# A change to a kernel

A Trainium2 kernel in raw Bass. Each change is traced through the code before it is run; then its result is given, and at the end why.

## The inputs

The reference program's inputs, by name, type and shape:

~~~text
x: float32 [6250, 128]
src: int32 [100000]
dst: int32 [100000]
edge_attr_32: float32 [100000, 32]
edge_weight: float32 [100000]
L0_gnn_W1: float32 [128, 128]
L0_gnn_b1: float32 [128]
L0_gnn_W2: float32 [128, 1]
L0_gnn_b2: float32 [1]
L0_gnn_W4: float32 [128, 128]
L0_gnn_b4: float32 [128]
L1_gnn_W0: float32 [128, 128]
L1_gnn_b0: float32 [128]
L1_gnn_W1: float32 [128, 128]
L1_gnn_b1: float32 [128]
L1_gnn_attention: float32 [2, 4, 32]
L1_gnn_scale: float32 [2, 4, 32]
L1_gnn_offset: float32 [2, 4, 32]
L2_gnn_Wq: float32 [128, 128]
L2_gnn_bq: float32 [128]
L2_gnn_Wk: float32 [128, 128]
L2_gnn_bk: float32 [128]
L2_gnn_Wv: float32 [128, 128]
L2_gnn_bv: float32 [128]
L2_gnn_We: float32 [32, 8]
L2_gnn_be: float32 [8]
L2_gnn_Wo: float32 [128, 128]
L2_gnn_bo: float32 [128]
L2_gnn_ln1_g: float32 [128]
L2_gnn_ln1_b: float32 [128]
L2_gnn_W1: float32 [128, 512]
L2_gnn_b1: float32 [512]
L2_gnn_W2: float32 [512, 128]
L2_gnn_b2: float32 [128]
L2_gnn_ln2_g: float32 [128]
L2_gnn_ln2_b: float32 [128]
L3_gnn_W1: float32 [128, 128]
L3_gnn_a_src1: float32 [4, 32]
L3_gnn_a_dst1: float32 [4, 32]
L3_gnn_b1: float32 [128]
L3_gnn_W2: float32 [128, 128]
L3_gnn_a_src2: float32 [4, 32]
L3_gnn_a_dst2: float32 [4, 32]
L3_gnn_b2: float32 [128]
~~~

## The kernel

This version passes the check below. Parts that the changes do not touch are left out, as marked.

~~~python
import concourse.bass as bass
from concourse import mybir
from contextlib import ExitStack
F32 = mybir.dt.float32
I32 = mybir.dt.int32
BF16 = mybir.dt.bfloat16
ALU = mybir.AluOpType
ACT = mybir.ActivationFunctionType
AX = mybir.AxisListType
N = 6250
E = 100000
D = 128
P = 128
# ... lines 14 to 20 left out
KB = 7
KG = NB // KB
# ... lines 23 to 28 left out
ZS = 3
ROW = 132
ITEM = 138
TURN = {0: 0, 2: 1, 3: 2, 4: 3}
# ... lines 33 to 35 left out
GW = [256, 136, 264, 136, 136]
VO = [128, 0, 128, 0, 0]
SW = [129, 136, 144, 136, 136]
ZW = [ROW, ROW, ROW, 4, 4]
GMAX, SMAX = max(GW), max(SW)
# ... lines 41 to 45 left out
    def __init__(self, sem, start=0):
        self.sem, self.count = sem, start
# ... lines 48 to 51 left out
def build(nc, a, out):
    with ExitStack() as ctx:
        def sb(name, shape, dt=F32):
            return ctx.enter_context(nc.sbuf_tensor(name, shape, dt))
        def sem(name):
            return ctx.enter_context(nc.semaphore(name))
        def dram(name, shape, dt=F32):
            return nc.dram_tensor(name, shape, dt, kind="Internal").ap()
        table = {p: dram(f"table{p}", [NP, GW[p]]) for p in TURN}
        dst_table = [dram(f"dst_table{p}", [NP, ZW[p]]) for p in range(5)]
# ... lines 62 to 71 left out
        rows = sb("rows", [P, 2 * B * GMAX])
# ... lines 73 to 76 left out
        X = sb("X", [P, NB, D])
        aux = sb("aux", [P, NB, 136])
        src = sb("src", [P, CH + 2 * B], I32)
        cont = sb("cont", [P, CH])
        digits = sb("digits", [P, CH])
        colf = sb("colf", [P, P])
        place = sb("place", [P, 2, B], I32)
        spot = sb("spot", [P, B])
        ew = sb("ew", [P, CH])
        bias = sb("bias", [P, len(BIAS), D])
        ident = sb("ident", [P, P])
        ones = sb("ones", [P, P])
        onesb = sb("onesb", [P, P], BF16)
        bias3 = sb("bias3", [P, 2 * D], BF16)
        bias3f = sb("bias3f", [P, 2 * D], BF16)
        lncol = sb("lncol", [P, 2])
        chains = [sb(f"chain{k}", [P, P]) for k in range(2)]
        fars = [sb(f"far{k}", [P, P]) for k in range(2)]
        WA = [sb(f"WA{p}", [P, 256 if p < 3 else 136]) for p in range(5)]
        Wv = sb("Wv", [P, D])
        Wo = sb("Wo", [P, D])
        W1 = sb("W1", [P, 4 * D])
        W2 = sb("W2", [P, 4, D])
        Web = sb("Web", [P, 32])
        beb = sb("beb", [P, 8])
        b2b = sb("b2b", [P, 1])
        b1c = sb("b1c", [P, 4])
        eps = sb("eps", [P, 2])
        attr = sb("attr", [P, 2, B * 32])
        idx = sb("idx", [P, 2, B], I32)
        cg = sb("cg", [P, 2, B])
        nf = sb("nf", [P, 8 * (B + 1) + 1])
        sc = sb("sc", [P, 8 * (B + 1)])
        fm = sb("fm", [P, 8 * (B + 1)])
        mx = sb("mx", [P, 8 * (B + 1)])
        df = sb("df", [P, 8 * (B + 1)])
        wt = sb("wt", [P, 2, B])
        nidx = sb("nidx", [P, 3, NB + KB], I32)
        indeg = sb("indeg", [P, NB])
        small = sb("small", [P, 12, 56])
        fixi = sb("fixi", [P, 4], I32)
        fixr = sb("fixr", [P, SMAX])
        fixm = sb("fixm", [P, 4, 8])
        fixk = sb("fixk", [P, 16])
        zrow = sb("zrow", [P, ROW])
# ... lines 122 to 127 stand in the diff
        t1 = rows[:, o + KB * P:o + 2 * KB * P].rearrange("p (b d) -> p b d", d=P)
        t2 = rows[:, o + 2 * KB * P:o + 3 * KB * P].rearrange("p (b d) -> p b d", d=P)
        o += 3 * KB * P
        zsts = [rows[:, o + k * KB * ROW:o + (k + 1) * KB * ROW] for k in range(ZS)]
        slim_at = 4 * KB * P
        x1s = [t2, rows[:, o:o + KB * P].rearrange("p (b d) -> p b d", d=P)]
        yq = rows[:, o + KB * P:o + 2 * KB * P].rearrange("p (b d) -> p b d", d=P)
        mixed = [t1, yq]
        dflat = dstf[:, :, :, :].rearrange("p s b d -> p (s b d)")
        hT = dflat[:, 0:4 * KB * P].rearrange("p (c n) -> p c n", c=4)
        sflat = small[:, :, :].rearrange("p a b -> p (a b)")
        halves = small[:, 7, 0:KB * 6].rearrange("p (b k) -> p b k", k=6)
        spreadv = small[:, 8, 0:KB * 2].rearrange("p (b k) -> p b k", k=2)
        ntile = B * P
        LB = CH // 7
        def hot(tile, at, w):
            half = B * w // 2
            return tile[:, at:at + half].bitcast(BF16).rearrange("p (b w) -> p b w", b=B)
        def hot_turned(tile, at, w):
            half = B * w // 2
            return tile[:, at:at + half].bitcast(BF16).rearrange("p (w b) -> p w b", b=B)
        dsti = ebuf[:, 0:CH].bitcast(I32)
        dstF = ebuf[:, CH:2 * CH]
        coli = ebuf[:, 2 * CH:2 * CH + P].bitcast(I32)
        nodei = ebuf[:, 2 * CH + P:2 * CH + P + NB].bitcast(I32)
        numbers_at = 2 * B * ITEM
        numbers = hot_turned(ebuf, numbers_at, P)
        hotS = hot_turned(ebuf, numbers_at + ntile // 2, P)
        hotSH = hot_turned(ebuf, 0, NB)
        early_hotS = [hotS, hot_turned(ebuf, 2240, P)]
        early_hotSH = [hotSH, hot_turned(ebuf, 2240 + ntile // 2, NB)]
        mark = ebuf[:, numbers_at + ntile // 2:numbers_at + ntile // 2 + CH]
        ex = df
        o = numbers_at + ntile
        tmpm = ebuf[:, o:o + P]
        tmp2 = ebuf[:, o + P:o + 2 * P]
        nodef = ebuf[:, o + 256:o + 256 + NB]
        cnt = ebuf[:, o + 306:o + 306 + NB]
        base = ebuf[:, o + 356:o + 356 + NB]
        incl = ebuf[:, o + 406:o + 406 + NB]
        has = ebuf[:, o + 456:o + 456 + NB]
        scr = ebuf[:, o + 506:o + 506 + NB]
        endf = ebuf[:, o + 556:o + 556 + NB]
        highi = dflat[:, 0:CH].bitcast(I32)
        highf = dflat[:, CH:2 * CH]
# ... lines 173 to 178 left out
        dhotL = [hot_turned(rows, s * ntile // 2, P) for s in range(2)]
        dhotH = [hot_turned(rows, ntile + s * (B * NB // 2), NB) for s in range(2)]
        o = ntile + B * NB
        dlowb = rows[:, o:o + CH // 2].bitcast(BF16)
        dhighb = rows[:, o + CH // 2:o + CH].bitcast(BF16)
        o += CH
        dcnt = rows[:, o:o + NB]
        dincl = rows[:, o + 64:o + 64 + NB]
        begf = rows[:, o + 128:o + 128 + NB]
        dends = rows[:, o + 192:o + 192 + NB]
        dhas = rows[:, o + 256:o + 256 + NB]
        dscr = rows[:, o + 320:o + 320 + NB]
# ... lines 191 to 194 left out
        o = 2 * B * GMAX - 5 * D
        parts3f = [rows[:, o + k * D:o + (k + 1) * D].bitcast(BF16) for k in range(3)]
        rest3f = rows[:, o + 3 * D:o + 5 * D]
        outer = dflat[:, 512:512 + 2 * ITEM].rearrange("p (e k) -> p e k", k=ITEM)
        cslast = [outer[:, e, ITEM - 1:ITEM] for e in range(2)]
        hotL = [hot_turned(rows, s * ntile // 2, P) for s in range(2)]
        same = [hot(rows, ntile + s * ntile // 2, P) for s in range(2)]
        hotH = [hot_turned(rows, 2 * ntile + s * (B * NB // 2), NB) for s in range(2)]
        o = 2 * ntile + B * NB
        picked = rows[:, o:o + B * NB].rearrange("p (b w) -> p b w", w=NB)
        o += B * NB
        lows = [hot(msg, s * ntile // 2, P) for s in range(2)]
        hotT = [sums[:, s * ntile:(s + 1) * ntile].rearrange("p (b w) -> p b w", b=B) for s in range(2)]
        aflat = attr[:, :, :].rearrange("p s k -> p (s k)")
        endT = aflat[0:NB, 0:P]
        cell = aflat[:, 0:CH].rearrange("p (w b) -> p w b", b=16)
        payload = ebuf[:, 0:2 * B * ITEM].rearrange("p (s b k) -> p s b k", s=2, b=B)
        srows = [rows[:, k * (B + 1) * ITEM:(k + 1) * (B + 1) * ITEM].rearrange("p (b k) -> p b k", k=ITEM) for k in range(3)]
        attrT = rows[:, 3 * (B + 1) * ITEM:3 * (B + 1) * ITEM + 512]
        exqs = [rows[:, 6760 + k * 64:6760 + k * 64 + 4 * (B + 1)] for k in range(2)]
        ssums = [sums[:, 0:B * 136], sums[:, B * 136:2 * B * 136], dflat[:, 1792:1792 + B * 136]]
        psA = ctx.enter_context(nc.psum_tensor("psA", [P, 4096], F32))
        psMf = psA[:, 0:2048]
        psM = psMf.rearrange("p (a b) -> p a b", b=512)
        psT = psA[:, 2048:3072]
        psX = psA[:, 3072:4096]
        msgp = psA[:, 0:B * max(FW)]
        gated = psA[:, 2 * D:(B + 2) * D]
        exq = psA[:, B * max(FW):B * max(FW) + 8 * (B + 1)]
        chain_msg = psA[:, 0:(B + 1) * 132]
        chain_gate = rows[:, 5120:5120 + (B + 1) * 132]
        chain_exq = psA[:, 2048:2048 + 4 * (B + 1)]
        held = psA[:, 2048:2048 + B * D].rearrange("p (b d) -> p b d", d=D)
        heldS = psA[:, 0:B * ROW].rearrange("p (b d) -> p b d", d=ROW)
        seen_at = 2048
        seenf = psA[:, seen_at:seen_at + CH]
        seen = seenf.rearrange("p (w b) -> p w b", b=16)
        earlier = psA[:, seen_at + CH:seen_at + CH + P]
        nodep = psA[:, seen_at + CH + P:seen_at + CH + P + 1]
        lowg = psA[:, seen_at + CH + P + 1:seen_at + CH + P + 1 + 7 * B]
        RANKS = [(0, 10, 3072), (10, B, 3584)]
        cells = psA[:, 3968:3968 + NB]
        dcells = psM[:, 3, 0:NB]
        AR = 11
        msg_at = [j * ROW for j in range(AR)] + [1536 + j * ROW for j in range(B - AR)]
        w2p = psA[:, 2048 + B * D:2048 + B * D + D]
        mm256 = psMf[:, 0:KB * 256].rearrange("p (b d) -> p b d", d=256)
        mmX = psX[:, 0:KB * D].rearrange("p (b d) -> p b d", d=D)
        mmO = psMf[:, 0:KB * D].rearrange("p (b d) -> p b d", d=D)
        mmH = psMf[:, 0:KB * D].rearrange("p (b d) -> p b d", d=D)
        mmA = psMf[:, KB * D:KB * (D + 8)].rearrange("p (b d) -> p b d", d=8)
        loaded_first = sem("loaded_first")
        loaded = sem("loaded")
        dst_in = sem("dst_in")
        src_in = sem("src_in")
# ... lines 250 to 255 stand in the diff
        dbase_asked = sem("dbase_asked")
        dbase_sums = sem("dbase_sums")
        attr_ready = sem("attr_ready")
        sort_open = sem("sort_open")
        payload_ready = sem("payload_ready")
        held_copied = sem("held_copied")
        ones_ready = sem("ones_ready")
        keys_in = sem("keys_in")
        sorted_landed = [sem(f"sorted_landed{k}") for k in range(3)]
        sorted_used = sem("sorted_used")
        pass_saved = [sem(f"pass_saved{k}") for k in range(3)]
        front_step = sem("front_step")
        gates_ready = sem("gates_ready")
        states_turned = sem("states_turned")
        weighed = sem("weighed")
        tail_scaled = sem("tail_scaled")
        zeroed = sem("zeroed")
        slim_zeroed = sem("slim_zeroed")
        zero_tile = sem("zero_tile")
        pool_const = sem("pool_const")
        consts = sem("consts")
        ends_ready = sem("ends_ready")
        endsT_ready = sem("endsT_ready")
        ends_copied = sem("ends_copied")
        ends_saved = sem("ends_saved")
        diag_ready = sem("diag_ready")
        diag_done = sem("diag_done")
        chains_ready = sem("chains_ready")
        first_ready = sem("first_ready")
        first_end = sem("first_end")
        index_ready = sem("index_ready")
        fix1_ready = sem("fix1_ready")
        keys_ready = sem("keys_ready")
        lowT_done = sem("lowT_done")
        lowT_copied = sem("lowT_copied")
        low_saved = sem("low_saved")
        hist_ready = sem("hist_ready")
        hist_used = sem("hist_used")
        base_asked = sem("base_asked")
        base_sums = sem("base_sums")
        base_ready = sem("base_ready")
        place_ready = sem("place_ready")
        sort_out = [sem(f"sort_out{s}") for s in range(2)]
        built = sem("built")
        prefix_done = sem("prefix_done")
# ... lines 301 to 318 left out
        dve_step = sem("dve_step")
# ... lines 320 to 367 left out
        n_mm = sem("n_mm")
# ... lines 369 to 373 left out
        tab_saved = sem("tab_saved")
        dtab_saved = sem("dtab_saved")
        scattered = [sem(f"scattered{k}") for k in range(ZS)]
# ... lines 377 to 383 left out
        def zslot(ph, g):
            if ph < 3:
                return zsts[g % ZS]
            return dflat[:, slim_at + g % ZS * KB * 4:slim_at + (g % ZS + 1) * KB * 4]
# ... lines 388 to 390 left out
        def scattered_at(ph, g):
            turns = -(-(KG - g % ZS) // ZS)
            return 16 * KB * (ph * turns + g // ZS + 1)
# ... lines 394 to 400 left out
        def _(sp):
# ... lines 402 to 478 left out
            for ph in range(6):
                if ph < 5:
                    for g in range(KG if ph else 0):
                        sp.wait_ge(n_stage, KG * ph + g + 1)
                        if ph != 1:
                            sp.dma_start(table[ph].rearrange("(b p) w -> p b w", p=P)[:, grp(g), :],
                                         stage[:, 0:KB * GW[ph]].rearrange("p (b w) -> p b w", b=KB)).then_inc(tab_saved, 16)
                        sp.dma_start(dst_table[ph].rearrange("(b p) w -> p b w", p=P)[:, grp(g), :],
                                     zslot(ph, g)[:, 0:KB * ZW[ph]].rearrange("p (b w) -> p b w", b=KB)).then_inc(dtab_saved, 16)
# ... lines 488 to 508 left out
                for g in range(KG - ZS, KG):
                    sp.wait_ge(scattered[g % ZS], scattered_at(ph, g))
                if ph == 0:
                    sp.wait_ge(diag_done, 1)
                if ZW[ph] == 4:
                    sp.dma_start(dflat[:, 0:CH * 4], view.rearrange("p c d -> p (c d)")).then_inc(slim_in, 16)
                if ZW[ph] == ROW:
# ... lines 516 to 539 left out
        def _(pool):
# ... lines 541 to 554 left out
            pool.affine_select(out=ident[:, :], in_=ident[:, :], compare_op=ALU.not_equal, fill=1.0, base=0,
                               pattern=[[-1, P]], channel_multiplier=1).then_inc(pool_const, 1)
            pool.affine_select(out=tmpm, in_=ones[:, :], compare_op=ALU.is_gt, fill=0.0, base=0,
                               pattern=[[1, P]], channel_multiplier=-1).then_inc(pool_const, 1)
            pool.affine_select(out=tmp2, in_=ones[:, :], compare_op=ALU.is_gt, fill=0.0, base=0,
                               pattern=[[-1, P]], channel_multiplier=1).then_inc(pool_const, 1)
            def scatter_edges():
                for g in range(NG):
                    s = g % 2
                    pool.wait_ge(payload_ready, g + 1)
                    pool.wait_ge(place_ready, g + 1)
                    for j in range(B):
                        pool.indirect_dma_start(by_src[:, :], bass.IndirectOffsetOnAxis(ap=place[:, s, j:j + 1], axis=0),
                                                payload[:, s, j, :], None).then_inc(sort_out[s], 16)
            def gather_sums(ph, g):
                w = SW[ph - 1]
                order = 2 if ph == 2 else 0
                if g >= NS:
                    pool.wait_ge(nrow_used, KG * (ph - 1) + g - NS + 1)
                for b in range(KB):
                    k = g * KB + b
                    pool.indirect_dma_start(nrows[g % NS][:, b * w:(b + 1) * w], None, states[ph - 1][:, :],
                                            bass.IndirectOffsetOnAxis(ap=nidx[:, order, k:k + 1], axis=0)).then_inc(nrow_in[g % NS], 16)
            def spread_rows(ph, g):
                pool.wait_ge(n_stage, KG * ph + g + 1)
                for b in range(KB):
                    k = g * KB + b
                    pool.indirect_dma_start(spread[ph][:, :], bass.IndirectOffsetOnAxis(ap=nidx[:, 1, k:k + 1], axis=0),
                                            zslot(ph, g)[:, b * ZW[ph]:(b + 1) * ZW[ph]], None,
                                            bounds_check=EP - 1, oob_is_err=False).then_inc(scattered[g % ZS], 16)
            for ph in range(6):
                if ph == 0:
                    pool.wait_ge(index_ready, 1)
                    pool.wait_ge(zeroed, 16 * NG)
                if ph == 1:
                    pool.wait_ge(empty_rows, 48)
                ahead = 4 if ph == 3 else 3
                for k in range(KG + ahead):
                    if ph and k < KG:
                        gather_sums(ph, k)
                    if ph < 5 and k >= ahead:
                        spread_rows(ph, k - ahead)
                if ph == 5:
                    continue
                if ph == 0:
                    pool.wait_ge(first_ready, 1)
# ... lines 601 to 607 stand in the diff
                    for g in range(KG - ZS, KG):
                        pool.wait_ge(scattered[g % ZS], scattered_at(ph, g))
                if ph == 1:
                    spreads_landed()
                    scatter_edges()
                    pool.wait_ge(firstsrc_ready, 1)
                    pool.wait_ge(ends1_saved, 16)
                    pool.indirect_dma_start(firstk[:, 0:1], None, ends_src[:, :],
                                            bass.IndirectOffsetOnAxis(ap=fixi[:, 2:3], axis=0)).then_inc(first1_end, 16)
                    pool.wait_ge(order_ready, 1)
# ... lines 618 to 624 stand in the diff
                            pool.wait_ge(idx_staged, g + (1 + TURN[ph] * (NG + 2)))
                            pool.wait_ge(rows_used, g + (1 + TURN[ph] * NG))
                            if g == 1 and ph < 3:
                                spreads_landed()
                            for j in range(B):
                                at = (s * B + j) * GW[ph]
                                pool.indirect_dma_start(rows[:, at:at + GW[ph]], None, table[ph][:, :],
                                                        bass.IndirectOffsetOnAxis(ap=idx[:, s, j:j + 1], axis=0)).then_inc(rows_landed[s], 16)
                    for s in range(2):
                        pool.wait_ge(sums_saved[s], 16 + 16 * IT * (TURN[ph] + 1))
                    pool.wait_ge(fix1_ready, 1)
                k = 2 if ph == 1 else 1
                pool.indirect_dma_start(fixr[:, 0:SW[ph]], None, states[ph][:, :],
                                        bass.IndirectOffsetOnAxis(ap=fixi[:, k:k + 1], axis=0)).then_inc(fix_in, 16)
                pool.wait_ge(fix_ready, ph + 1)
                pool.indirect_dma_start(states[ph][:, :], bass.IndirectOffsetOnAxis(ap=fixi[:, k:k + 1], axis=0),
                                        fixr[:, 0:SW[ph]], None).then_inc(fix_out, 16)
                pool.wait_ge(fix_out, 16 * (ph + 1))
        @block.tensor
        def _(pe):
            def turn(blocks, src_of):
                for b in range(blocks):
                    last = pe.transpose(psT[:, b * P:(b + 1) * P], src_of(b), ident[:, :])
                return last
            pe.wait_ge(pool_const, 8)
            pe.wait_ge(consts, 1)
            pe.matmul(dcells, ident[:, :], zrow[:, 0:NB], start=True, stop=True)
            pe.matmul(cells, ident[:, :], zrow[:, 0:NB], start=True, stop=True)
            for g in range(NG):
                s = g % 2
                pe.wait_ge(dhist_ready, g + 1)
                for j in range(B):
                    m = pe.matmul(dcells, dhotL[s][:, :, j], dhotH[s][:, :, j], start=False, stop=True, skip_group_check=True)
                m.then_inc(dhist_used, 1)
            pe.matmul(dcells, ident[:, :], zrow[:, 0:NB], start=False, stop=True, skip_group_check=True).then_inc(dhist_done, 1)
            pe.wait_ge(dbase_asked, 1)
            pe.matmul(psX[:, 0:NB], tmpm, dcnt, start=True, stop=True)
            pe.matmul(psX[:, 64:64 + NB], ones[:, :], dcnt, start=True, stop=True).then_inc(dbase_sums, 1)
            pe.wait_ge(ends_ready, 1)
            pe.transpose(psX[0:NB, 128:128 + P], dends, ident[:, :]).then_inc(endsT_ready, 1)
            pe.wait_ge(keys_ready, 1)
            for b in range(7):
                m = pe.transpose(psT[0:LB, b * P:(b + 1) * P], lowf[:, b * LB:(b + 1) * LB], ident[:, :])
            m.then_inc(lowT_done, 1)
            pe.wait_ge(loaded_first, 16 * FIRST_LOADS)
# ... lines 670 to 815 left out
                            for q in range(4):
                                w = P if q < 3 else 64
                                m = pe.transpose(psT[0:w, q * P:(q + 1) * P], attr[:, s, q * P:q * P + w], ident[:, :])
                            m.then_inc(attr_turned, 1)
                            pe.wait_ge(attr_copied, g + 2)
                            pe.wait_ge(ebias_kept, g + 1)
                            for q in range(4):
                                w = P if q < 3 else 64
                                m = pe.matmul(psX[:, q * 32:q * 32 + w // 4], attrT[0:w, q * P:(q + 1) * P], Web[0:w, 0:w // 4],
                                              start=True, stop=True)
                            m.then_inc(ebias_done, 1)
                H, F, d1 = HEADS[ph], FW[ph], HD1[ph]
                last = sums[:, (B + B - 1) * SW[ph]:2 * B * SW[ph]]
                pe.wait_ge(sums_ready, NG * (ph + 1))
                if ph == 0:
                    pe.matmul(psX[:, 0:F], chains[0][:, :], last[:, 0:F], start=True, stop=True).then_inc(st_carry, 1)
                    source_bases()
                    continue
                pe.wait_ge(st_diag, ph)
                for k in range(H // 4):
                    m = pe.matmul(psM[:, k, :], ones[:, :], dflat[:, k * 512:(k + 1) * 512], start=True, stop=True)
                m.then_inc(st_max, 1)
                pe.wait_ge(st_exp, ph)
                for h in range(H):
                    m = pe.transpose(psM[:, 2 + h // 4, h % 4 * P:(h % 4 + 1) * P], dflat[:, 1024 + h * P:1024 + (h + 1) * P], ident[:, :])
                m.then_inc(st_turn, 1)
                pe.wait_ge(st_copy, ph)
                for h in range(H):
                    m = pe.matmul(psX[:, h * d1:(h + 1) * d1], dflat[:, 2048 + h * P:2048 + (h + 1) * P],
                                  last[:, h * d1:(h + 1) * d1], start=True, stop=True)
                m.then_inc(st_carry, 1)
        @block.scalar
        def _(act):
            n = [0]
            def load_first(dst_ap, src_ap):
                act.dma_start(dst_ap, src_ap).then_inc(loaded_first, 16)
            def load_bias(how, name):
                how(bias[:, bb(name), :], a[name].rearrange("(o d) -> o d", o=1).to_broadcast([P, D]))
            act.wait_ge(zero_tile, 5)
            act.wait_ge(dst_in, 48)
            load_first(WA[0][:, 0:D], a["L0_gnn_W1"])
            load_first(WA[0][:, D:2 * D], a["L0_gnn_W4"])
            load_bias(load_first, "L0_gnn_b1")
            load_bias(load_first, "L0_gnn_b4")
            load_first(X[:, 0:NB - 1, :], a["x"][0:(NB - 1) * P, :].rearrange("(b p) d -> p b d", p=P))
            load_first(X[0:ROWS, NB - 1, :], a["x"][(NB - 1) * P:N, :])
# ... lines 862 to 870 stand in the diff
                act.wait_ge(lowT_done, 1)
                act.activation(lowT[:, 0:4, :].rearrange("r b c -> r (b c)"), psT[0:LB, 0:512], ACT.Copy)
                act.activation(lowT[:, 4:7, :].rearrange("r b c -> r (b c)"), psT[0:LB, 512:7 * P], ACT.Copy).then_inc(lowT_copied, 1)
            def source_ends():
                act.wait_ge(ends1_T, 1)
                act.wait_ge(ends_saved, 16)
                act.activation(endT, psT[0:NB, 0:P], ACT.Copy).then_inc(ends1_copied, 1)
            def payloads():
                act.wait_ge(ones_ready, 1)
                act.wait_ge(ew_in, 48)
                act.wait_ge(src_in, 48)
                for g in range(NG):
                    s, ce = g % 2, slice(g * B, (g + 1) * B)
                    act.wait_ge(dst_used, 2 + NG + g + 1)
                    if g >= 2:
                        act.wait_ge(sort_out[s], 16 * B * (g // 2))
                    act.activation(payload[:, s, :, 0:ROW].rearrange("p b (h d) -> p b h d", d=33)[:, :, :, 0:32],
                                   heldS[:, :, 0:D].rearrange("p b (h d) -> p b h d", d=32), ACT.Copy)
                    act.activation(payload[:, s, :, ROW:ROW + 4], heldS[:, :, D:ROW], ACT.Copy).then_inc(held_copied, 1)
                    act.activation(payload[:, s, :, ITEM - 2], ew[:, ce], ACT.Copy)
                    act.activation(payload[:, s, :, ITEM - 1], src[:, ce], ACT.Copy).then_inc(payload_ready, 1)
            def sorted_pass():
                n = 4 * (B + 1)
                def exponentials(g):
                    act.wait_ge(scores_ready, NG + g + 1)
                    act.activation(exqs[g % 2], df[:, 0:n], ACT.Exp).then_inc(weights_ready, 1)
                def scale_tail(g):
                    act.wait_ge(weighed, g + 1)
                    for j in range(AR, B):
                        for h in range(4):
                            w = h * (B + 1) + j + 1
                            m = act.activation(psA[:, msg_at[j] + 33 * h:msg_at[j] + 33 * (h + 1)], srows[g % 3][:, j + 1, 33 * h:33 * (h + 1)],
                                               ACT.Copy, scale=exqs[g % 2][:, w:w + 1])
                    m.then_inc(tail_scaled, 1)
                exponentials(0)
                for g in range(NG):
                    scale_tail(g)
                    act.wait_ge(attr_turned, g + 3)
                    act.activation(attrT[:, 0:3 * P], psT[:, 0:3 * P], ACT.Copy)
                    act.activation(attrT[0:64, 3 * P:4 * P], psT[0:64, 3 * P:4 * P], ACT.Copy).then_inc(attr_copied, 1)
                    if g < NG - 1:
                        exponentials(g + 1)
                    act.wait_ge(sums_ready, NG + g + 1)
                    act.dma_start(states[1][0:EP, :].rearrange("(p c) w -> p c w", c=CH)[:, g * B:(g + 1) * B, :].rearrange("p b w -> p (b w)"),
                                  ssums[g % 3]).then_inc(pass_saved[g % 3], 16)
            low_digits()
            t = Steps(n_t)
            aq = Steps(n_act)
            ff = Steps(n_ff)
            for ph in range(6):
                def turned(how=ACT.Copy):
                    t.add()
                    act.wait_ge(n_t, t.value())
                    act.activation(xT[:, 0:512], psT[:, 0:512], how)
                    act.activation(xT[:, 512:KB * P], psT[:, 512:KB * P], how).then_inc(n_xT, 1)
                def exponentials(g):
                    act.wait_ge(exp_asked, KG * (ph - 4) + g + 1)
                    act.activation(small[:, 4 - 2 * (g % 2), 0:56], small[:, 3 - 3 * (g % 2), 0:56], ACT.Exp).then_inc(exp_done, 1)
                def call(o_ap, i_ap, f, **kw):
                    aq.add()
                    act.wait_ge(n_act, aq.value())
                    act.activation(o_ap, i_ap, f, **kw).then_inc(n_actd, 1)
                def root(k, n, e):
                    if n == KB:
                        call(small[:, k, 0:n], spreadv[:, :, 1], ACT.Sqrt, scale=1.0, bias=eps[:, e:e + 1])
                    else:
                        call(small[:, k, 0:n], small[:, k, 0:n], ACT.Sqrt, scale=n / (KB * D), bias=eps[:, e:e + 1])
                def centre(k, tile, done):
                    act.wait_ge(n_norm, k + 1)
                    for b in range(KB):
                        m = act.activation(tile[:, b, :], tile[:, b, :], ACT.Identity, scale=small[:, 10, b:b + 1], bias=small[:, 9, b:b + 1])
                    m.then_inc(done, 1)
                def inner(k):
                    root(1, KB, 0)
                    centre(2 * KG + max(2 * k - 1, 0), x1s[k % 2], x1_ready)
                def outer_second(k):
                    root(1, KB, 0)
                    centre(2 * KG + 2 * k + 2 - int(k == KG - 1), yq, y_ready)
                def evict(g):
                    act.wait_ge(n_mm, KG + g + 1)
# ... lines 951 to 957 stand in the diff
                    act.activation(msg[:, 0:KB * D].rearrange("p (b d) -> p b d", d=D), mm256[:, :, 0:D], ACT.Relu).then_inc(n_evict, 1)
                def normed(g):
                    act.wait_ge(n_norm, KG * 4 + g + 1)
                    for b in range(KB):
                        m = act.activation(X[:, g * KB + b, :], mixed[g % 2][:, b, :], ACT.Identity, scale=small[:, 10, b:b + 1], bias=small[:, 9, b:b + 1])
                    m.then_inc(n_stage, 1)
                def features(g):
                    if ph == 1:
                        root(1, KB, 0)
                        centre(g, t1, n_x)
                    if ph == 2:
                        root(1, 28, 1)
                        root(1, KB, 0)
                        centre(KG + g, t1, n_x)
                    if ph == 4:
                        turned(ACT.Relu)
                        if g < KG - 1:
                            exponentials(g + 1)
                        act.wait_ge(n_stage, KG * ph + g + 1)
                        act.activation(aux[:, grp(g), 0:D], mm256[:, :, 0:D], ACT.Copy).then_inc(own_kept, 1)
                    if ph == 5:
                        if g:
                            normed(g - 1)
                        if g < KG - 1:
                            exponentials(g + 1)
                        root(1, KB, 0)
                    if ph in (0, 1, 2):
                        turned()
                    if ph in (1, 2):
                        act.activation(X[:, grp(g), :], t1[:, :, 0:D], ACT.Copy).then_inc(n_kept, 1)
                def keep(g):
                    turned()
                    act.activation(X[:, grp(g), :], yq, ACT.Copy).then_inc(n_kept, 1)
                if ph == 3:
                    turned()
                    inner(0)
                    for k in range(KG):
                        turned()
                        for i in range(8):
                            ff.add()
                            act.wait_ge(n_ff, ff.value())
                            act.activation(hT[:, i // 2, i % 2 * 448:(i % 2 + 1) * 448], psM[:, 2 + i % 2, 0:448], ACT.Gelu,
                                           scale=1.0, bias=b1c[:, i // 2:i // 2 + 1]).then_inc(n_gelu, 1)
                        if k < KG - 1:
                            turned()
                        if k:
# ... lines 1004 to 1031 left out
                else:
                    act.wait_ge(rows_used, 2 + TURN[ph] * NG)
# ... lines 1034 to 1042 left out
                for it in range(IT if ph != 1 else 0):
                    for s in range(2):
                        g = it * 2 + s
                        act.wait_ge(scores_ready, g + (1 + ph * NG))
                        if ph == 0:
                            act.activation(ex[:, s * B:(s + 1) * B], ex[:, s * B:(s + 1) * B], ACT.Exp, scale=-1.0, bias=b2b[:, 0:1]).then_inc(gate_ready, 1)
                            act.wait_ge(weights_ready, g + 1)
                            for j in range(B):
                                at = (s * B + j) * GW[0] + D
                                m = act.activation(gated[:, j * D:(j + 1) * D], rows[:, at:at + D], ACT.Copy, scale=wt[:, s, j:j + 1])
# ... lines 1053 to 1055 left out
                        else:
                            n = H * (B + 1)
                            act.activation((chain_exq if ph >= 3 else exq)[:, 0:n], df[:, 0:n], ACT.Exp).then_inc(weights_ready, 1)
                            act.wait_ge(sums_saved[s], it * 16 + (16 + 16 * IT * TURN[ph]))
# ... lines 1060 to 1067 left out
                        act.wait_ge(rows_used, g + (3 + TURN[ph] * NG))
# ... lines 1069 to 1075 left out
                        if ph:
                            act.wait_ge(next_ready, g + 1 + TURN[ph] * NG - NG)
# ... lines 1078 to 1091 left out
        def _(dve):
# ... lines 1093 to 1511 left out
            for ph in range(6):
                if ph < 5:
                    st4 = stage[:, 0:KB * GW[ph]].rearrange("p (b w) -> p b w", b=KB)
# ... lines 1515 to 1517 left out
                    elif ph == 2:
                        link(dve.memset(h4(st4[:, :, D:GW[2]], 8)[:, :, :, 16:17], 1.0))
                    elif ph > 2:
                        link(dve.memset(h4(st4[:, :, 0:132], 4)[:, :, :, 32:33], 1.0))
# ... lines 1522 to 1586 left out
                        dve.wait_ge(nrow_in[g % NS], nrow_at(ph, g))
                        R = nrows[g % NS][:, 0:KB * SW[ph - 1]].rearrange("p (b w) -> p b w", b=KB)
                    if ph == 1:
                        link(tt(f1, Xg, R[:, :, D:D + 1].to_broadcast([P, KB, D]), ALU.mult))
                        tell(tt(f1, f1, R[:, :, 0:D], ALU.subtract), usd)
                        link(tt(f1, f1, Ag, ALU.add))
                        centre(f1)
                    if ph == 2:
                        Rh = h4(R[:, :, 0:F], 4)
                        link(ts(sm(2, 4), Rh[:, :, :, 32], 1e-10, ALU.max))
                        link(dve.reciprocal(sm(2, 4), sm(2, 4)))
                        tell(tt(h4(f1, 4), Rh[:, :, :, 0:32], sm(2, 4).unsqueeze(3).to_broadcast([P, KB, 4, 32]), ALU.mult), usd)
                        norm(f1, f2, 4, f1)
                        link(tt(f1, f1, bcol("scale0"), ALU.mult))
                        link(tt(f1, f1, Ag, ALU.add))
                        link(tt(f1, f1, Xg, ALU.add))
                        centre(f1)
                    if ph in (4, 5):
                        Rh = h4(R[:, :, 0:F], 4)
                        both = small[:, 4 - 2 * (g % 2), 0:56]
                        e1 = both[:, 0:28].rearrange("p (b h) -> p b h", h=4)
                        e2 = both[:, 28:56].rearrange("p (b h) -> p b h", h=4)
                        mix = f1 if ph == 4 else mixed[g % 2]
                        dve.wait_ge(exp_done, KG * (ph - 4) + g + 1)
                        link(tt(sm(6, 4), Rh[:, :, :, 32], e1, ALU.mult))
                        link(tt(sm(6, 4), sm(6, 4), e2, ALU.add))
                        link(dve.reciprocal(sm(6, 4), sm(6, 4)))
                        pair = both.rearrange("p (k c) -> p k c", k=2)
                        link(tt(pair, pair, small[:, 6, 0:28].unsqueeze(1).to_broadcast([P, 2, 28]), ALU.mult))
                        if ph == 5 and g >= 2:
                            dve.wait_ge(n_stage, KG * 5 + g - 1)
                        tell(tt(h4(mix, 4), Rh[:, :, :, 0:32], e1.unsqueeze(3).to_broadcast([P, KB, 4, 32]), ALU.mult), usd)
                        if ph == 5 and g:
                            take_spread()
                        link(tt(h4(f2, 4), h4(Ag, 4), e2.unsqueeze(3).to_broadcast([P, KB, 4, 32]), ALU.mult))
                        link(tt(mix, mix, f2, ALU.add))
                        if ph == 4:
                            tell(tt(mix, mix, bcol("L3_gnn_b1"), ALU.add), x)
                        else:
                            link(tt(mix, mix, bcol("L3_gnn_b2"), ALU.add))
                        if g < KG - 1:
                            ask_exponentials(g + 1)
                        if ph == 5:
                            link(stt(mix, mix, 0.0, Xg, ALU.max, ALU.add))
                            ask_spread(mix)
                def tables(g):
# ... lines 1633 to 1644 stand in the diff
                    scores = mmA if ph == 3 else mm256[:, :, D:D + 8]
                    m2 = mm256[:, :, D:2 * D]
                    if ph == 0:
                        link(cp(st4[:, :, 0:D], m1))
                        link(cp(st4[:, :, D:2 * D], X[:, grp(g), :]))
                        link(tt(Ag, m2, bcol("L0_gnn_b4"), ALU.add))
                        spread_free()
                        tell(tt(z3[:, :, 0:D], m1, bcol("L0_gnn_b1"), ALU.add), stg)
                        link(tt(Ag, Ag, indeg[:, grp(g)].unsqueeze(2).to_broadcast([P, KB, D]), ALU.mult))
                        link(tt(Ag, Ag, X[:, grp(g), :], ALU.add))
                    if ph == 1:
                        link(tt(f2, z3[:, :, 0:D], bcol("att"), ALU.mult))
                        link(red(sm(2, 4), h4(f2, 4)))
                        tell(stt(z3[:, :, D:ROW], sm(2, 4), 0.2, sm(2, 4), ALU.mult, ALU.max), stg)
                        norm(f3, f2, 4, f3)
                        link(tt(f3, f3, bcol("scale1"), ALU.mult))
                        tell(tt(Ag, f3, bcol("offset1"), ALU.add), opn)
                    if ph == 2:
                        link(tt(st4[:, :, 0:D], m1, bcol("L2_gnn_bq"), ALU.add))
                        link(tt(h4(st4[:, :, D:GW[2]], 8)[:, :, :, 0:16], h4(mmX, 8), h4(bcol("L2_gnn_bv"), 8), ALU.add))
                        spread_free()
                        tell(tt(z3[:, :, 0:D], m2, bcol("L2_gnn_bk"), ALU.add), stg)
                    if ph in (3, 4):
                        link(cp(h4(st4[:, :, 0:132], 4)[:, :, :, 0:32], h4(m1, 4)))
                        if ph == 3:
                            link(cp(Ag, m1))
                        link(cp(st4[:, :, 132:136], scores[:, :, 0:4]))
                        spread_free()
                        link(cp(z3, scores[:, :, 4:8]))
                        link(tt(sm(2, 4), st4[:, :, 132:136], z3, ALU.add))
                        tell(stt(aux[:, grp(g), D:D + 4], sm(2, 4), 0.2, sm(2, 4), ALU.mult, ALU.max), stg)
                if ph == 3:
                    head(0)
                    inner(0)
                    head(1)
                    for k in range(KG):
                        if k:
                            outer_first(k - 1)
                        if k >= 2:
                            tables(k - 2)
                        if k:
                            outer_second(k - 1)
                        if k < KG - 1:
                            inner(k + 1)
                        if k < KG - 2:
                            head(k + 2)
# ... lines 1691 to 1736 left out
                if ZW[ph] == 4:
# ... lines 1738 to 1744 left out
                if ph != 1:
                    for s in range(2):
                        dve.wait_ge(sums_saved[s], 16 + 16 * IT * TURN[ph])
# ... lines 1748 to 1751 left out
                    link(dve.memset(held[:, B - 1, :], 0.0)) if ZW[ph] == ROW else None
# ... lines 1753 to 1756 left out
                ru = Steps(rows_used, 2 + NG * TURN.get(ph, 0))
# ... lines 1758 to 1761 left out
                wide = int(ZW[ph] == ROW)
# ... lines 1763 to 1792 left out
                def turn(it, last):
                    for s in range(2):
                        g = it * 2 + s
                        ahead = not (last and s)
                        G3 = rows[:, s * B * GW[ph]:(s + 1) * B * GW[ph]].rearrange("p (b w) -> p b w", b=B)
# ... lines 1798 to 1800 left out
                        dve.wait_ge(rows_landed[s], it * (16 * B) + (16 * B + TURN[ph] * IT * 16 * B))
# ... lines 1802 to 1813 left out
                        else:
# ... lines 1815 to 1822 left out
                            if g:
                                dve.wait_ge(next_ready, g + (TURN[ph] - 1) * NG)
# ... lines 1825 to 1830 left out
                            dve.wait_ge(sums_saved[s], it * 16 + (16 + 16 * IT * TURN[ph]))
# ... lines 1832 to 1895 left out
                if ph > 1:
                    dve.wait_ge(next_ready, TURN[ph] * NG)
# ... lines 1898 to 1950 left out
~~~

## The check

Each version is built for the chip and then run in the instruction-level simulator with its race detector on. The run must end, and the outputs must be finite and agree with the reference within bounds. A version can fail by a data race, a semaphore race, a deadlock, NaN or inf, wrong values, a read of memory that it has not written, or a refusal by the build. The simulator fills memory that was never written with NaN and refuses most reads of bytes that still belong to an earlier tile.

## Change 1, to the kernel above

~~~diff
--- before.py
+++ after.py
@@ -122,6 +122,7 @@
         chunkf = sb("chunkf", [P, 3])
         firstk = chunkf[:, 2:3]
         stage = rows[:, 0:KB * GMAX]
+        first_stage = [stage, rows[:, KB * (GMAX + P):KB * (GMAX + 3 * P)]]
         nrows = [sums[:, k * KB * SMAX:(k + 1) * KB * SMAX] for k in range(NS)]
         o = KB * GMAX
         xT = rows[:, o:o + KB * P]
@@ -250,6 +251,8 @@
         ew_in = sem("ew_in")
         zeros_ready = sem("zeros_ready")
         rest_cleared = sem("rest_cleared")
+        tab_first = [sem(f"tab_first{k}") for k in range(2)]
+        dtab_first = [sem(f"dtab_first{k}") for k in range(ZS)]
         dhist_ready = sem("dhist_ready")
         dhist_used = sem("dhist_used")
         dhist_done = sem("dhist_done")
@@ -601,7 +604,11 @@
                     pool.wait_ge(ends_saved, 16)
                     pool.indirect_dma_start(firstk[:, 0:1], None, ends[:, :],
                                             bass.IndirectOffsetOnAxis(ap=fixi[:, 1:2], axis=0)).then_inc(first_end, 16)
-                pool.wait_ge(dtab_saved, 16 * KG * (ph + 1))
+                if ph == 0:
+                    for k in range(ZS):
+                        pool.wait_ge(dtab_first[k], 16 * -(-(KG - k) // ZS))
+                else:
+                    pool.wait_ge(dtab_saved, 16 * KG * ph)
                 pool.indirect_dma_start(zrow[:, 0:ZW[ph]], None, dst_table[ph][:, :],
                                         bass.IndirectOffsetOnAxis(ap=fixi[:, 0:1], axis=0)).then_inc(zfirst_in, 16)
                 def spreads_landed():
@@ -618,7 +625,11 @@
                     for k in range(3):
                         pool.wait_ge(pass_saved[k], 16 * -(-(NG - k) // 3))
                 else:
-                    pool.wait_ge(tab_saved, 16 * KG * (TURN[ph] + 1))
+                    if ph == 0:
+                        for k in range(2):
+                            pool.wait_ge(tab_first[k], 16 * -(-(KG - k) // 2))
+                    else:
+                        pool.wait_ge(tab_saved, 16 * KG * TURN[ph])
                     for it in range(IT):
                         for s in range(2):
                             g = it * 2 + s
@@ -862,9 +873,9 @@
             def save_first_tables(g):
                 act.wait_ge(n_stage, g + 1)
                 act.dma_start(table[0].rearrange("(b p) w -> p b w", p=P)[:, grp(g), :],
-                              stage[:, 0:KB * GW[0]].rearrange("p (b w) -> p b w", b=KB)).then_inc(tab_saved, 16)
+                              first_stage[g % 2][:, 0:KB * GW[0]].rearrange("p (b w) -> p b w", b=KB)).then_inc(tab_first[g % 2], 16)
                 act.dma_start(dst_table[0].rearrange("(b p) w -> p b w", p=P)[:, grp(g), :],
-                              zslot(0, g)[:, 0:KB * ZW[0]].rearrange("p (b w) -> p b w", b=KB)).then_inc(dtab_saved, 16)
+                              zslot(0, g)[:, 0:KB * ZW[0]].rearrange("p (b w) -> p b w", b=KB)).then_inc(dtab_first[g % ZS], 16)
             act.wait_ge(endsT_ready, 1)
             act.activation(endT, psX[0:NB, 128:128 + P], ACT.Copy).then_inc(ends_copied, 1)
             def low_digits():
@@ -951,7 +962,7 @@
                     z3 = zslot(1, g)[:, 0:KB * ROW].rearrange("p (b w) -> p b w", b=KB)
                     if g:
                         act.wait_ge(n_open, g)
-                        act.wait_ge(dtab_saved, 16 * (KG + g))
+                        act.wait_ge(dtab_saved, 16 * g)
                     if g >= ZS:
                         act.wait_ge(scattered[g % ZS], scattered_at(1, g - ZS))
                     act.activation(z3[:, :, 0:D], mm256[:, :, D:2 * D], ACT.Relu)
@@ -1633,12 +1644,20 @@
                     Ag = aux[:, grp(g), 0:D]
                     mm.add()
                     dve.wait_ge(n_evict, g + 1) if ph == 1 else dve.wait_ge(n_mm, mm.value())
-                    if g and ph != 1:
-                        dve.wait_ge(tab_saved, 16 * (KG * TURN[ph] + g))
+                    if ph == 0:
+                        st4 = first_stage[g % 2][:, 0:KB * GW[0]].rearrange("p (b w) -> p b w", b=KB)
+                        if g >= 2:
+                            dve.wait_ge(tab_first[g % 2], 16 * (g // 2))
+                    else:
+                        st4 = stage[:, 0:KB * GW[ph]].rearrange("p (b w) -> p b w", b=KB)
+                        if g and ph != 1:
+                            dve.wait_ge(tab_saved, 16 * (KG * (TURN[ph] - 1) + g))
                     z3 = zslot(ph, g)[:, 0:KB * ZW[ph]].rearrange("p (b w) -> p b w", b=KB)
                     def spread_free():
-                        if g:
-                            dve.wait_ge(dtab_saved, 16 * (KG * ph + g))
+                        if ph == 0 and g >= ZS:
+                            dve.wait_ge(dtab_first[g % ZS], 16 * (g // ZS))
+                        if ph and g:
+                            dve.wait_ge(dtab_saved, 16 * (KG * (ph - 1) + g))
                         if g >= ZS:
                             dve.wait_ge(scattered[g % ZS], scattered_at(ph, g - ZS))
                     m1 = mmH if ph == 3 else mm256[:, :, 0:D]
~~~

### Trace

1. Hunks in diff order.
 - Adds `first_stage`: `stage`, and a second view of `rows` from `KB * (GMAX + P)` to `KB * (GMAX + 3 * P)`.
 - Adds semaphores `tab_first[0..1]` and `dtab_first[0..2]`.
 - Pool, before the `zrow` gather: phase 0 waits on the three `dtab_first`, later phases on `dtab_saved` at `16 * KG * ph`.
 - Pool, before the row gathers: phase 0 waits on the two `tab_first`, the others on `tab_saved` at `16 * KG * TURN[ph]`.
 - ScalarE `save_first_tables`: new source slot and new increments.
 - ScalarE phase 1 evict: wait becomes `16 * g`.
 - VectorE `tables`: `st4` chosen by `g`, phase 0 waits on the new semaphores, later targets shrink by one phase.

2. Sizes. `attr` holds `B * 32` columns in three pieces of 128 and one of 64, 448 in all, so B = 14. `cell` splits CH in 16s and LB is CH // 7; 100000 edges over 128 partitions give CH = 784, hence NG = 56 and IT = 28. KB = KG = 7, GMAX = 264. `rows` is 2*14*264 = 7392 columns wide.

3. Placement of the second slot. `stage` is columns 0..1848, and phase 0 uses 7*256 = 1792 of them. `xT` is 1848..2744. The new slot is 7*392 = 2744 to 7*648 = 4536, width 1792 = 7*256, exactly the width of `first_stage[g % 2][:, 0:KB * GW[0]]`. `zsts` begin at 1848 + 2688 = 4536 and end at 7308. The slot therefore touches neither `xT` nor any z slot; it lies exactly on `t1` (2744..3640) and `t2` (3640..4536).

4. Does anything use `t1` or `t2` in phase 0? ScalarE `features` in phase 0 calls only `turned()`, which writes `xT`; the copy from `t1` is for phases 1 and 2. The VectorE phase 0 branch of `tables` writes `st4`, `Ag` and z3, with no f1, f2 or f3. `x1s` and `mixed` serve phases 3 and 5. The printed phase 0 code leaves the region free.

5. Does the earlier destination sort still own these bytes? `dhotL` is 0..1792 and `dhotH` 1792..2478. `dlowb` is 2478..2870, `dhighb` 2870..3262, `dcnt` 3262..3311, and `dends` 3454..3503, with `dscr` ending at 3631. So the new slot covers bytes that the old phase 0 table code never rewrote. PE reads `dcnt` in the matmuls that raise `dbase_sums`, and `dends` in the transpose that raises `endsT_ready`. Both stand before the phase 0 table matmuls in PE order. The Trainium skill's TensorE page says matmuls complete in program order, so the `n_mm` wait at the top of `tables(1)` comes after both reads. The `ends` table is printed as going through `endT` in `attr`, not from `dends` directly. The VectorE computation over `begf`, `dincl` and the rest is left out in lines 1093 to 1511, which stand before the phase loop on the same engine. Lines 173 to 178 and 191 to 194 are also left out; no printed line puts a DMA source into 2744..4536.

6. Phase 0 stage reuse. g = 0 uses slot 0 and g = 1 slot 1, no wait. g = 2 waits `tab_first[0]` >= 16, which only the DMA of g = 0 can supply, since the DMA of g = 2 is issued after `n_stage` 3. g = 3 waits `tab_first[1]` >= 16, g = 4 slot 0 >= 32, g = 5 slot 1 >= 32, g = 6 slot 0 >= 48. Before each wait the increments in question are exactly those issued on that semaphore. Up to two table DMAs are now in flight, but on separate semaphores. The DMA page warns that two in flight on one semaphore can fill each other's count; the split by slot keeps that from happening here.

7. z slots. Could g = 1 overwrite what g = 0 is still saving? g = 1 writes zsts[1], g = 2 zsts[2]. g = 3 returns to slot 0 and waits `dtab_first[0]` >= 16; g = 4 waits [1] >= 16, g = 5 [2] >= 16, g = 6 [0] >= 32. The scatter reader is still covered by `scattered[g % ZS]` at `scattered_at(0, g - 3)`. Both readers of each slot are waited for before `tell(tt(z3...))`. Closed.

8. Publication order. `st4` copies and the `Ag` op go through `link`, then z3 raises `n_stage`; ScalarE waits `g + 1` and issues both DMAs from `first_stage[g % 2]` and `zslot(0, g)`. The parity agrees on both sides, and both halves of each 256-wide block are written, so no unwritten column is saved.

9. Pool totals in phase 0. `tab_first`: ceil(7/2) = 4 gives 64 for g = 0, 2, 4, 6; ceil(6/2) = 3 gives 48 for g = 1, 3, 5. `dtab_first`: ceil(7/3) = 3 gives 48, then ceil(6/3) = 2 gives 32, ceil(5/3) = 2 gives 32. All match the increments issued. The first gather slot, columns 0..3584, and the second, 3584..7168, overlap both stage slots. Pool reaches them only after every table save has landed, so there is no write over a pending read, and DRAM reads of `table[0]` and `dst_table[0]` are ordered.

10. Shifted counts. `dtab_saved` now starts with phase 1 on SP: 7 saves per phase. ScalarE evict g = 1 waits 16, g = 6 waits 96: correct. Pool phase 1 waits 112, phase 4 448: correct. VectorE `spread_free` in phase 2, g = 1 waits 16*(7+1) = 128, and phase 4, g = 6 waits 16*(21+6) = 432: correct. `tab_saved` starts with phase 2 (TURN 1): VectorE g = 1 waits 16, g = 6 96; phase 3 g = 1 waits 128; Pool waits 112, 224, 336 for phases 2, 3, 4. SP skips `tab_saved` in phase 1 and no printed wait expects it there. Would a stale wait remain? None in the printed lines; lines 488 to 508 and 1004 to 1031 are left out.

11. Python scope: `st4` is now assigned in both branches inside `tables`, so each use has a value. The phase 2 and later ones `memset` of `stage` still hits the same bytes the inner view names. Five extra semaphores against the 256 on the core, of which some are reserved: the full list is left out.

12. Is there a new cycle? Phase 0 VectorE waits for fewer earlier saves than before, each issued by ScalarE after an `n_stage` already raised. Nothing waits on a later step. On entry to phase 1, `t1` is written only after `nrow_in`, from Pool gathers that follow the phase 0 `tab_first` waits; no save from slot 1 can be open then.

13. Weighing. No fault stands in the printed lines. The riskiest new access is the g = 1 write to columns 2744..4536, over `dcnt` and `dends`; PE order together with the `n_mm` wait closes it, with a remainder of risk in the omitted view definitions. The forecast is that it passes.

Verdict before the run: it passes the check (chance of passing: 81 in 100).

### Result

The version passed the check. It also gave the right result on a Trainium2 chip.

## Why change 1 passed

A near version failed with a data race:

~~~text
RaceCondition: Single-core race (core 0)
WRITE(rows) without proper synchronization with prior op READ(rows) that updates dtab_first0 to 16, but this WRITE only waited on dtab_first0 >= 0. The prior op is SDMA packets on HWDGE queue of Activation (qActDynamicHW) engines 0,1,2,3,4,5,6,7,8,9,10,11,12,13,14,15 (#7 on engine 0).
Prior Instruction I-22162 : ACT DMACopy out=[dt.float32@dst_table0_set:[[132, 128], [16896, 7], [1, 132]]] in=[dt.float32@rows_set+4536:[[7392, 128], [132, 7], [1, 132]]] queue=qActDynamicHW mode=Copy oob_is_err=True cce_op=AluOpType.bypass single_packet=False ant_dge_precooked=True  update:S[dtab_first0]+=16
[cut]
~~~

From that version to this one:

~~~diff
--- before.py
+++ after.py
@@ -123,5 +123,5 @@
         firstk = chunkf[:, 2:3]
         stage = rows[:, 0:KB * GMAX]
-        first_stage = [stage, rows[:, KB * (GMAX + 2 * P):KB * (GMAX + 4 * P)]]
+        first_stage = [stage, rows[:, KB * (GMAX + P):KB * (GMAX + 3 * P)]]
         nrows = [sums[:, k * KB * SMAX:(k + 1) * KB * SMAX] for k in range(NS)]
         o = KB * GMAX
~~~

The easiest place to break is the address of the second staging slot inside `rows`. The passing line is `first_stage = [stage, rows[:, KB * (GMAX + P):KB * (GMAX + 3 * P)]]`. With KB 7, GMAX 264 and P 128 it is columns 2744 to 4536. It starts where `xT` ends (2744) and stops where `zsts[0]` begins, so it lies on `t1` and `t2`, which no printed phase 0 line uses.

The near version used `GMAX + 2 * P` to `GMAX + 4 * P`: columns 3640 to 5432. That overlaps `zsts[0]`, columns 4536 to 5460, in 896 columns. The message names the reader: the ScalarE DMA into `dst_table0` from `rows_set+4536`, seven blocks of 132, raising `dtab_first0` to 16. The writer is not printed; it is likely VectorE's `st4` copy for g = 1. That copy waits on no `dtab_first`, since `spread_free()` comes later and waits only from `g >= ZS`, which fits "only waited on dtab_first0 >= 0".

The rule comes from code and message: a tile must not share columns with a DMA source unless its writer is ordered after that DMA, for example by a wait of its own or through another engine's. Within the slots, `tab_first[g % 2]` and `dtab_first[g % ZS]` give that wait, with one table save in flight per semaphore, as the Trainium skill's DMA page asks.

The trace in hindsight. The forecast was right. Step 3 decided it, with 2744..4536 placed exactly between `xT` and `zsts`; steps 6 and 7 closed slot reuse. The numbers recount: `rows` 7392 wide, `dcnt` at 3262, `tab_first` totals 64 and 48, `dtab_first` totals 48, 32 and 32, shifted targets 128, 432 and 448. Step 8's "no unwritten column is saved" argues only from the 256-wide table block; the z slot is saved 132 wide while the printed phase 0 write covers `0:D`, so the last four columns rested on left-out lines. Steps 5, 10 and 11 also rested on left-out lines (earlier readers, stale waits, semaphore count). The pass settles these for the checker, and the chip run gave the right result.

To carry over. When a second buffer is carved as a view out of a shared tile, compute its first and last column and compare both edges with every view still being read, DMA sources included. A semaphore for the new buffer's own reuse does not protect a neighbour it overlaps.
